# A change to a kernel

A Trainium2 kernel in Tile for eight cores. Each change is traced through the code before it is run; then its result is given, and at the end why.

## The inputs

From the reference program:

~~~python
kernel_name = 'mk_seq_postln_d1_jaxref_r8_2de4f1'
_drawn_inputs = setup_float32
def setup_float32(seed: int=0):
    np.random.seed(seed)
    _w = jnp.asarray
    def _L0_attn_setup():
        import jax, jax.numpy as jnp
        import numpy as np
        B, S, D = (8, 512, 128)
        H, DK, DV, L = (8, 64, 64, 32)
        key = jax.random.key(0)
        ks = jax.random.split(key, 6)
        x = jax.random.normal(ks[0], (B, S, D), dtype=jnp.float32)
        sd = 1.0 / np.sqrt(D)
        Wq = jax.random.normal(ks[1], (D, H * DK), dtype=jnp.float32) * sd
        Wk = jax.random.normal(ks[2], (D, H * DK), dtype=jnp.float32) * sd
        Wv = jax.random.normal(ks[3], (D, H * DV), dtype=jnp.float32) * sd
        betas = jax.random.normal(ks[4], (1, H, 1, DV), dtype=jnp.float32)
        Wo = jax.random.normal(ks[5], (H * DV, D), dtype=jnp.float32) * (1.0 / np.sqrt(H * DV))
        return {'x': x, 'Wq': Wq, 'Wk': Wk, 'Wv': Wv, 'betas': betas, 'Wo': Wo}
    _L0_attn_in = _L0_attn_setup()
    def _L0_ffn_setup():
        import jax, jax.numpy as jnp
        import numpy as np
        B, S, H, F, E = (4, 256, 128, 512, 8)
        key = jax.random.key(0)
        ks = jax.random.split(key, 8)
        s = 1.0 / np.sqrt(H)
        sf = 1.0 / np.sqrt(F)
        return {'x': jax.random.normal(ks[0], (B, S, H), jnp.float32), 'wr': jax.random.uniform(ks[1], (H, E), jnp.float32, -s, s), 'br': jax.random.uniform(ks[2], (E,), jnp.float32, -s, s), 'w1': jax.random.uniform(ks[3], (E, H, F), jnp.float32, -s, s), 'b1': jax.random.uniform(ks[4], (E, F), jnp.float32, -s, s), 'w2': jax.random.uniform(ks[5], (E, F, H), jnp.float32, -sf, sf), 'b2': jax.random.uniform(ks[6], (E, H), jnp.float32, -sf, sf)}
    _L0_ffn_in = _L0_ffn_setup()
    _d = {'L0_attn_x': _L0_attn_in['x'], 'L0_attn_Wq': _L0_attn_in['Wq'], 'L0_attn_Wk': _L0_attn_in['Wk'], 'L0_attn_Wv': _L0_attn_in['Wv'], 'L0_attn_betas': _L0_attn_in['betas'], 'L0_attn_Wo': _L0_attn_in['Wo'], 'L0_ffn_wr': _L0_ffn_in['wr'], 'L0_ffn_br': _L0_ffn_in['br'], 'L0_ffn_w1': _L0_ffn_in['w1'], 'L0_ffn_b1': _L0_ffn_in['b1'], 'L0_ffn_w2': _L0_ffn_in['w2'], 'L0_ffn_b2': _L0_ffn_in['b2']}
    _x0 = _d['L0_attn_x']
    _d['L0_attn_x'] = jax.random.normal(jax.random.fold_in(jax.random.key(0), 1), (1, 2048, 128), dtype=_x0.dtype)
    del _x0
    return _d
def setup_float32(seed=0):
    import zlib
    import numpy as np
    out = dict(_drawn_inputs(seed))
    spreads = {}
    factors = {'L0_ffn_b1': 3.144}
    for name, (base, spread) in spreads.items():
        noise = np.random.default_rng([zlib.crc32(name.encode()), seed]).standard_normal(out[name].shape)
        drawn = base * np.exp(spread * noise) if base else spread * noise
        out[name] = jnp.asarray(drawn.astype(out[name].dtype))
    for name, factor in factors.items():
        out[name] = (out[name] * factor).astype(out[name].dtype)
    return out
def setup_inputs():
    return {k: jnp.asarray(v).astype(jnp.bfloat16) for k, v in setup_float32(0).items()}
~~~

## The kernel

This version passes the check below.

~~~python
import numpy as np
import ml_dtypes
import concourse.bass as bass
from concourse import mybir
BF = mybir.dt.bfloat16
F32 = mybir.dt.float32
U32 = mybir.dt.uint32
AF = mybir.ActivationFunctionType
ALU = mybir.AluOpType
AX = mybir.AxisListType
def input_shard_spec():
    return {"L0_attn_x": (None, ("core_a", "core_b", "hbm"), None)}
def _consts():
    p = np.arange(128)
    ident = np.eye(128, dtype=np.float32)
    cen = np.concatenate([ident - 1.0 / 128.0, np.zeros((128, 8), np.float32), np.full((128, 4), 1.0 / 128.0, np.float32)], axis=1)
    ktab = np.where(p[:, None, None] == p[None, None, :], np.arange(8, dtype=np.float32)[None, :, None], 99.0)
    ktab = np.broadcast_to(ktab, (128, 8, 128)).reshape(128, 1024)
    iota = np.broadcast_to(np.arange(128, dtype=np.float32)[None, :], (128, 128))
    z0 = np.zeros((128, 4, 65), np.float32)
    z0[:, :, 64] = 1.0 / 64.0
    win = np.zeros((128, 15, 128), np.float32)
    win[:, 8:] = ident[:, None, :]
    bf = ml_dtypes.bfloat16
    misc = np.concatenate([cen, z0.reshape(128, 260), iota], axis=1)
    return ident.astype(bf), misc.astype(bf), ktab.astype(bf), win.reshape(128, 1920).astype(bf)
def kernel(tc, ins, outs):
    nc = tc.nc
    x, out = ins["L0_attn_x"], outs[0]
    c_id, c_misc, c_k, c_win = _consts()
    d_id = nc.inline_tensor(c_id, name="cst_id")
    d_misc = nc.inline_tensor(c_misc, name="cst_misc")
    d_k = nc.inline_tensor(c_k, name="cst_k")
    d_win = nc.inline_tensor(c_win, name="cst_win")
    PE = nc.tensor
    V = nc.vector
    S = nc.scalar
    G = nc.gpsimd
    SY = nc.sync
    with tc.sbuf_pool(name="sb", bufs=1) as sb, tc.psum_pool(name="ps", bufs=1) as ps, tc.manual_schedule():
        PS = ps.tile([128, 4096], F32, offset=0, name="PS")
        def R(b, c0, n):
            return PS[:, b * 512 + c0:b * 512 + c0 + n]
        def RB(b, c0, n):
            return R(b, c0, n // 2).bitcast(BF)
        def R2(b, c0, n):
            return PS[:, b * 512:b * 512 + 1024].rearrange("p (r f) -> p r f", r=2)[:, :, c0:c0 + n]
        def T(shape, name, dt=BF):
            return sb.tile(shape, dt, name=name)
        def T2(shape, name, dt=BF):
            return [sb.tile(shape, dt, name=f"{name}{t}") for t in range(2)]
        xt = T([128, 2, 128], "xt")
        wq = T([128, 512], "wq")
        wk = T([128, 512], "wk")
        wv = T([128, 512], "wv")
        wo = T([128, 4, 128], "wo")
        bet = T([128, 4], "bet")
        wr = T([128, 8], "wr")
        brb = T([128, 8], "brb")
        w1 = T([128, 8, 512], "w1")
        w2 = T([128, 8, 512], "w2")
        b1p = T([128, 512], "b1p")
        b2p = T([128, 128], "b2p")
        idt = T([128, 128], "idt")
        misc = T([128, 528], "misc")
        ktab = T([128, 1024], "ktab")
        dg = T([128, 8, 128], "dg")
        ident = idt[:]
        cen = misc[:, 0:128]
        cmat = misc[:, 0:136]
        z0 = misc[:, 140:400]
        iota = misc[:, 400:528]
        SY.dma_start(out=xt[:], in_=x[0].rearrange("(t p) f -> p t f", p=128))
        S.dma_start(out=idt[:], in_=d_id[:, :])
        SY.dma_start(out=wk[:], in_=ins["L0_attn_Wk"][:, :])
        S.dma_start(out=wv[:], in_=ins["L0_attn_Wv"][:, :])
        SY.dma_start(out=wq[:], in_=ins["L0_attn_Wq"][:, :])
        SY.dma_start(out=bet[:], in_=ins["L0_attn_betas"][0, :, 0, :].rearrange("(c r) d -> (r d) c", r=2))
        SY.dma_start(out=wo[:], in_=ins["L0_attn_Wo"][:, :].rearrange("(c p) f -> p c f", p=128))
        SY.dma_start(out=wr[:], in_=ins["L0_ffn_wr"][:, :])
        SY.dma_start(out=misc[:], in_=d_misc[:, :])
        S.preload_act_table_set("natural_log_exp_and_others")
        inv = T([128, 128], "inv")
        zer = T([128, 260], "zer")
        vg = T2([128, 8, 65], "vg")
        V.memset(inv[:], 1.0 / 128.0)
        ones = T([128, 128], "ones")
        V.memset(ones[:], 1.0)
        V.memset(zer[:], 0.0)
        for t in range(2):
            V.memset(vg[t][:, :, 64:65], 1.0)
        pid = G.partition_id()
        G.dma_start(out=dg[:].rearrange("p a b -> p (a b)"), in_=d_win[:, bass.ds(pid * 128, 1024)])
        G.memset(b1p[:], 0.0)
        G.memset(b2p[:], 0.0)
        SY.dma_start(out=ktab[:], in_=d_k[:, :])
        SY.dma_start(out=brb[:], in_=ins["L0_ffn_br"][:].partition_broadcast(128))
        SY.dma_start(out=b1p[0:8, :], in_=ins["L0_ffn_b1"][:, :])
        SY.dma_start(out=b2p[0:8, :], in_=ins["L0_ffn_b2"][:, :])
        w1d = ins["L0_ffn_w1"][:, :, :].rearrange("e d f -> d e f")
        w2d = ins["L0_ffn_w2"][:, :, :].rearrange("e (p c) h -> p e (c h)", c=4)
        ones4 = ones[:].unsqueeze(1).to_broadcast([128, 4, 128])
        def fill(b, n):
            for _ in range(n):
                PE.matmul(R(b, 0, 512).rearrange("p (a f) -> p a f", a=4), inv[:], ones4, start=True, stop=True)
        def addone(b):
            PE.matmul(R(b, 0, 512).rearrange("p (a f) -> p a f", a=4), inv[:], ones4, start=True, stop=False, skip_group_check=True)
        TK = [slice(0, 128), slice(128, 256)]
        def f4(ap):
            return ap.rearrange("p (a f) -> p a f", a=4)
        fill(7, 3)
        addone(2)
        addone(3)
        for t in range(2):
            PE.transpose(RB(0, 64 * t, 128), xt[:, t, :], ident)
        xT = T([128, 256], "xT")
        V.tensor_copy(xT[:], RB(0, 0, 256))
        sk = T2([128, 512], "sk")
        ek = T2([128, 512], "ek")
        for t in range(2):
            PE.matmul(R(2 + t, 0, 512), xT[:, TK[t]], wk[:], start=False, stop=True, skip_group_check=True)
        for t in range(2):
            PE.matmul(R(4 + t, 0, 512), xT[:, TK[t]], wv[:], start=True, stop=True)
        def v3(t):
            return R(4 + t, 0, 512).rearrange("p (h d) -> p h d", h=8)
        for t in range(2):
            S.activation(ek[t][:], R(2 + t, 0, 512), AF.Exp, bias=-1.0)
            V.scalar_tensor_tensor(sk[t][:], ek[t][:], 1.0, R(2 + t, 0, 512), ALU.min, ALU.max)
        for t in range(2):
            S.activation(vg[t][:, :, 0:64], v3(t), AF.Copy)
        kT = T2([128, 4, 128], "kT")
        qT = T2([128, 4, 128], "qT")
        eq = T2([128, 4, 128], "eq")
        sqT = T2([128, 4, 128], "sqT")
        def proj_k(t):
            for pr in range(4):
                PE.matmul(R(1, pr * 128, 128), wk[:, pr * 128:pr * 128 + 128], xT[:, TK[t]], start=True, stop=True)
        def proj_q(t):
            addone(0)
            for pr in range(4):
                PE.matmul(R(0, pr * 128, 128), wq[:, pr * 128:pr * 128 + 128], xT[:, TK[t]], start=False, stop=(pr == 3), skip_group_check=True)
        def copy_k(t):
            S.activation(kT[t][:], f4(R(1, 0, 512)), AF.Copy)
        def copy_q(t):
            S.activation(qT[t][:], f4(R(0, 0, 512)), AF.Copy, bias=-1.0)
        def exp_q(t):
            S.activation(eq[t][:], f4(R(0, 0, 512)), AF.Exp, bias=-1.0)
        def sq(t):
            V.scalar_tensor_tensor(sqT[t][:], eq[t][:], 1.0, f4(R(0, 0, 512)), ALU.min, ALU.max)
        proj_k(0)
        proj_q(0)
        copy_k(0)
        copy_q(0)
        exp_q(0)
        gt2 = T([128, 2, 4], "gt2", F32)
        gate = gt2[:, 0]
        gat1 = gt2[:, 1]
        clo = T([128, 8], "clo")
        woT = T([128, 4, 128], "woT")
        wof = T([128, 4, 128], "wof", F32)
        wsm = T([128, 4, 9], "wsm", F32)
        ohf = T2([128, 8], "ohf", F32)
        woat = T([128, 2, 4, 136], "woat")
        wolt = T([128, 2, 4, 8], "wolt")
        grt = T([128, 2, 4, 8], "grt", F32)
        woa = [woat[:, 0], woat[:, 1]]
        wol = [wolt[:, 0], wolt[:, 1]]
        def gates():
            S.activation(gate, bet[:], AF.Exp, scale=-1.0)
        def gates2(i):
            if i == 0:
                V.tensor_scalar(gate, gate, 1.0, None, ALU.add)
            elif i == 1:
                V.reciprocal(gate, gate)
            else:
                V.tensor_scalar(gat1, gate, -1.0, 1.0, ALU.mult, ALU.add)
        def wo_tr():
            for c in range(4):
                PE.transpose(RB(7, 64 * c, 128), wo[:, c, :], ident)
        def wr_mm():
            PE.matmul(R(6, 260, 8), cen, wr[:], start=True, stop=True)
        def wr_hi():
            V.tensor_copy(misc[:, 128:136], R(6, 260, 8))
        def wr_lo():
            V.tensor_tensor(clo[:], R(6, 260, 8), misc[:, 128:136], ALU.subtract)
        def wo_copy():
            S.activation(woT[:], RB(7, 0, 512).rearrange("p (a f) -> p a f", a=4), AF.Copy)
        def wo_mul():
            for c in range(4):
                o = R(6, 272 + c * 16, 9)
                PE.matmul(o, woT[:, c, :], misc[:, 128:137], start=True, stop=False, skip_group_check=True)
                PE.matmul(o[:, 0:8], woT[:, c, :], clo[:], start=False, stop=True, skip_group_check=True)
        def wo_f():
            S.activation(wsm[:], R(6, 272, 64).rearrange("p (a f) -> p a f", a=4)[:, :, 0:9], AF.Copy)
        def wo_gate():
            G.tensor_tensor(wof[:], wo[:], wsm[:, :, 8:9].to_broadcast([128, 4, 128]), ALU.subtract)
            G.tensor_tensor(woa[1][:, :, 0:128], wof[:], gat1.unsqueeze(2).to_broadcast([128, 4, 128]), ALU.mult)
            for k in range(2):
                G.tensor_tensor(grt[:, k], wsm[:, :, 0:8], gt2[:, k].unsqueeze(2).to_broadcast([128, 4, 8]), ALU.mult)
            G.tensor_copy(woat[:, :, :, 128:136], grt[:])
            G.tensor_tensor(wolt[:], grt[:], woat[:, :, :, 128:136], ALU.subtract)
            G.tensor_tensor(woa[0][:, :, 0:128], wof[:], gate.unsqueeze(2).to_broadcast([128, 4, 128]), ALU.mult)
        def hs(h):
            return slice(64 * (h % 2), 64 * (h % 2) + 64)
        def tot():
            for h in range(8):
                f = 65 * (h // 2)
                for t in range(2):
                    PE.matmul(R(6, f, 65)[hs(h), :], sk[t][:, h * 64:h * 64 + 64], vg[t][:, h, :], start=(t == 0), stop=(t == 1))
        def tot0():
            for h in range(8):
                PE.matmul(R(7, 65 * (h // 2), 65)[hs(h), :], sk[0][:, h * 64:h * 64 + 64], vg[0][:, h, :], start=True, stop=True)
        tb = T([128, 260], "tb")
        t0b = T([128, 4, 65], "t0b")
        every = T([128, 8, 260], "every")
        fin = T2([128, 128], "fin")
        allo = T2([128, 8, 128], "allo")
        def scores(t):
            for pr in range(4):
                for s in range(4):
                    for par in range(2):
                        r = slice(64 * par, 64 * par + 64)
                        q0 = slice(32 * s, 32 * s + 32)
                        PE.matmul(R(4 + par, 128 * t + 32 * pr, 32)[q0, :], qT[t][r, pr, q0], kT[t][r, pr, q0], start=True, stop=True)
        stb = T2([128, 4, 3, 65], "stb")
        sbk = (2, 1)
        def states(t):
            for s in (3, 2, 1):
                for h in range(8):
                    pr = h // 2
                    PE.matmul(R(sbk[t] + pr // 2, 195 * (pr % 2) + 65 * (s - 1), 65)[hs(h), :], sk[t][0:32 * s, h * 64:h * 64 + 64], vg[t][0:32 * s, h, :], start=True, stop=True)
        def copy_states(t, half, e):
            o = stb[t][:, 2 * half:2 * half + 2].rearrange("p a s f -> p (a s f)")
            i = R(sbk[t] + half, 0, 390)
            if e == "A":
                S.activation(o, i, AF.Copy)
            else:
                V.tensor_copy(o, i)
        mx = T2([128, 2, 4], "mx", F32)
        sd = T2([128, 2, 4, 32], "sd", F32)
        P = T2([128, 2, 4, 32], "P")
        Pn = T2([128, 2, 4, 32], "Pn")
        PT = T2([128, 2, 4, 32], "PT")
        sm = T2([128, 2, 4], "sm", F32)
        def sm_max(t):
            v = R2(4, 128 * t, 128).rearrange("p r (a k) -> p r a k", a=4)
            V.tensor_reduce(mx[t][:], v, AX.X, ALU.max)
        def sm_sub(t):
            v = R2(4, 128 * t, 128).rearrange("p r (a k) -> p r a k", a=4)
            V.tensor_tensor(sd[t][:], v, mx[t][:].unsqueeze(3).to_broadcast([128, 2, 4, 32]), ALU.subtract)
        def sm_exp(t):
            S.activation(P[t][:], sd[t][:], AF.Exp, scale=0.125)
        def sm_sum(t):
            V.tensor_reduce(sm[t][:], P[t][:], AX.X, ALU.add)
        def sm_rec(t):
            V.reciprocal(sm[t][:], sm[t][:])
        def sm_mul(t, e):
            e.tensor_tensor(Pn[t][:], P[t][:], sm[t][:].unsqueeze(3).to_broadcast([128, 2, 4, 32]), ALU.mult)
        def sm_tr(t):
            V.transpose(PT[t][:].rearrange("p r a k -> p (r a k)"), Pn[t][:].rearrange("p r a k -> p (r a k)"))
        asT = T2([128, 4, 4, 32], "asT")
        def seg_att(t):
            for h in range(8):
                for s in range(4):
                    r = slice(32 * s, 32 * s + 32)
                    PE.matmul(R(4 + s, 384 + 32 * (h // 2), 32)[hs(h), :], vg[t][r, h, 0:64], PT[t][r, h % 2, h // 2, :], start=True, stop=True)
        def copy_as(t, halves=(0, 1)):
            for half in halves:
                i = PS[:, (4 + 2 * half) * 512:(6 + 2 * half) * 512].rearrange("p (s f) -> p s f", s=2)[:, :, 384:512].rearrange("p s (c q) -> p s c q", c=4)
                S.activation(asT[t][:, :, 2 * half:2 * half + 2].rearrange("p c s q -> p s c q"), i, AF.Copy)
        nbk = ((3, 7), (4, 5))
        def nv(t, par, c0=0, n=260):
            return R(nbk[t][par], c0, n)
        def nv2(t):
            b0, b1 = nbk[t]
            v = PS[:].rearrange("p (b f) -> p b f", b=8)[:, b0:b1 + 1:b1 - b0, 0:260]
            return v.rearrange("p r (a k) -> p r a k", a=4)
        def mem_local(t):
            for par in range(2):
                r = slice(64 * par, 64 * par + 64)
                if t == 0:
                    PE.matmul(nv(t, par), sqT[t][r, 0, :], zer[r, :], start=True, stop=False, skip_group_check=True)
                else:
                    for pr in range(4):
                        PE.matmul(nv(t, par, 65 * pr, 65), sqT[t][r, pr, :], t0b[r, pr, :], start=(pr == 0), stop=False, skip_group_check=True)
            for pr in range(4):
                for s in (1, 2, 3):
                    for par in range(2):
                        r = slice(64 * par, 64 * par + 64)
                        q0 = slice(32 * s, 32 * s + 32)
                        PE.matmul(nv(t, par, 65 * pr, 65)[q0, :], sqT[t][r, pr, q0], stb[t][r, pr, s - 1, :], start=False, stop=False, skip_group_check=True)
        mp = T([128, 4, 65], "mp")
        def prior():
            PE.matmul(R(6, 0, 260), ident, z0, start=True, stop=False)
            for r8 in range(8):
                PE.matmul(R(6, 0, 260), dg[:, 7 - r8, :], every[:, r8, :], start=False, stop=(r8 == 7))
        def mem_prior(t):
            for pr in range(4):
                for par in range(2):
                    r = slice(64 * par, 64 * par + 64)
                    PE.matmul(nv(t, par, 65 * pr, 65), sqT[t][r, pr, :], mp[r, pr, :], start=False, stop=(pr == 3), skip_group_check=True)
        att = T2([128, 4, 2, 64], "att")
        rm = T2([128, 2, 4], "rm", F32)
        am = T2([128, 4, 128], "am")
        jk = T2([128, 128], "jk")
        var = T2([128, 1], "var", F32)
        rstd = T2([128, 1], "rstd", F32)
        lg = T2([128, 8], "lg", F32)
        x1 = T2([128, 128], "x1")
        m8 = T2([128, 8], "m8", F32)
        i8 = T2([128, 8], "i8", U32)
        fi = T2([128, 1], "fi", F32)
        D = T2([128, 1024], "D")
        oh = T2([128, 128], "oh")
        ohT = T2([128, 128], "ohT")
        xm = T2([128, 8, 128], "xm")
        def att_rec(t):
            v = nv2(t)
            V.reciprocal(rm[t][:], v[:, :, :, 64])
        def att_mul(t):
            v = nv2(t)
            V.tensor_tensor(att[t][:].rearrange("p a r d -> p r a d"), v[:, :, :, 0:64], rm[t][:].unsqueeze(3).to_broadcast([128, 2, 4, 64]), ALU.mult)
        def rp(t):
            return R(0, 136 * t, 136)
        def proj_early(t):
            r = rp(t)
            PE.matmul(r, xT[:, TK[t]], cmat, start=True, stop=False, skip_group_check=True)
            PE.matmul(r[:, 128:136], xT[:, TK[t]], clo[:], start=False, stop=False, skip_group_check=True)
            for c in range(4):
                a = asT[t][:, c].rearrange("p s q -> p (s q)")
                PE.matmul(r, a, woa[1][:, c, :], start=False, stop=False, skip_group_check=True)
                PE.matmul(r[:, 128:136], a, wol[1][:, c, :], start=False, stop=False, skip_group_check=True)
        def att_tr(t):
            for c in range(4):
                PE.transpose(RB(6, 64 * c, 128), att[t][:, c].rearrange("p b d -> p (b d)"), ident)
        def copy_am(t, i, e):
            o, p = am[t][:, 2 * i:2 * i + 2], RB(6, 128 * i, 256).rearrange("p (a f) -> p a f", a=2)
            if e == "A":
                S.activation(o, p, AF.Copy)
            else:
                V.tensor_copy(o, p)
        def proj_late(t):
            for c in range(4):
                PE.matmul(rp(t), am[t][:, c, :], woa[0][:, c, :], start=False, stop=False, skip_group_check=True)
                PE.matmul(rp(t)[:, 128:136], am[t][:, c, :], wol[0][:, c, :], start=False, stop=(c == 3), skip_group_check=True)
        def n1_sq(t):
            S.activation(jk[t][:], rp(t)[:, 0:128], AF.Square, scale=float(128 ** -0.5), accum_out=var[t][:])
        def n1_rs(t):
            S.activation(var[t][:], var[t][:], AF.Ln, bias=1e-5)
            S.activation(rstd[t][:], var[t][:], AF.Exp, scale=-0.5)
        def n1_x(t):
            S.activation(x1[t][:], rp(t)[:, 0:128], AF.Copy, scale=rstd[t][:])
        def rd_lg(t):
            V.scalar_tensor_tensor(lg[t][:], rp(t)[:, 128:136], rstd[t][:, 0:1], brb[:], ALU.mult, ALU.add)
        def rd_max(t):
            V.max(m8[t][:], lg[t][:])
        def rd_idx(t):
            V.max_index(i8[t][:], m8[t][:], lg[t][:])
        def rd_fi(t):
            V.tensor_copy(fi[t][:], i8[t][:, 0:1])
        def rd_D(t, i):
            V.tensor_scalar(D[t][:, 512 * i:512 * i + 512], ktab[:, 512 * i:512 * i + 512], fi[t][:, 0:1], None, ALU.is_equal)
        def rd_oh(t):
            V.tensor_scalar(oh[t][:], iota, fi[t][:, 0:1], None, ALU.is_equal)
            V.tensor_scalar(ohf[t][:], iota[:, 0:8], fi[t][:, 0:1], None, ALU.is_equal)
        xbk = (2, 0)
        def route_mm(t, i):
            PE.matmul(R(xbk[t] + i, 0, 512), x1[t][:], D[t][:, 512 * i:512 * i + 512], start=True, stop=True)
        def route_oh(t):
            PE.matmul(R(6, 256, 128), oh[t][:], ident, start=True, stop=True)
        def copy_xm(t, i, e):
            o, p = xm[t][:, 4 * i:4 * i + 4, :], f4(R(xbk[t] + i, 0, 512))
            if e == "A":
                S.activation(o, p, AF.Copy)
            else:
                V.tensor_copy(o, p)
        def copy_oh(t):
            V.tensor_copy(ohT[t][:], R(6, 256, 128))
        w1v = w1[:].rearrange("p e (f c) -> p e c f", c=4)
        b1v = b1p[:].rearrange("p (f c) -> p c f", c=4)
        w2v = w2[:].rearrange("p e (c h) -> p e c h", c=4)
        g = T2([128, 4, 128], "g")
        hbk = (4, 6)
        def up(t, i):
            for k in range(2):
                fc = 2 * i + k
                o = R(hbk[t] + i, 128 * k, 128)
                for e in range(8):
                    PE.matmul(o, w1v[:, e, fc, :], xm[t][:, e, :], start=(e == 0), stop=False)
                PE.matmul(o, b1v[:, fc, :], ohT[t][:], start=False, stop=True)
        def gelu(t, i):
            S.activation(g[t][:, 2 * i:2 * i + 2, :], R(hbk[t] + i, 0, 256).rearrange("p (a f) -> p a f", a=2), AF.Gelu)
        ym = T2([128, 8, 128], "ym")
        ybk = (2, 0)
        def rs(t):
            return R(4 + t, 0, 128)
        def res(t):
            PE.matmul(rs(t), ident, x1[t][:], start=True, stop=False, skip_group_check=True)
            PE.matmul(rs(t), ohT[t][:], b2p[:], start=False, stop=False, skip_group_check=True)
        def yloc(t, e):
            if t == 1 and e >= 6:
                return 6, 128 * (e - 6)
            return ybk[t] + e // 4, 128 * (e % 4)
        def down(t, e0, n):
            b, c = yloc(t, e0)
            for fc in range(4):
                PE.matmul(R(b, c, 128 * n), g[t][:, fc, :], w2v[:, e0:e0 + n, fc, :], start=(fc == 0), stop=(fc == 3))
        def mask_v(t, e0, n):
            b, c = yloc(t, e0)
            V.tensor_tensor(ym[t][:, e0:e0 + n, :], R(b, c, 128 * n).rearrange("p (a f) -> p a f", a=n), oh[t][:, e0:e0 + n].unsqueeze(2).to_broadcast([128, n, 128]), ALU.mult)
        def mask_s(t, e):
            S.activation(ym[t][:, e, :], R(*yloc(t, e), 128), AF.Copy, scale=ohf[t][:, e:e + 1])
        def esum(t, e0, n):
            for k in range(e0, e0 + n):
                PE.matmul(rs(t), ident, ym[t][:, k, :], start=False, stop=(k == 7), skip_group_check=True)
        st6 = T2([128, 6], "st6", F32)
        mv = T2([128, 2], "mv", F32)
        lv = T2([128, 1], "lv", F32)
        r2 = T2([128, 1], "r2", F32)
        def n2_st(t):
            V.bn_stats(st6[t][:], rs(t))
            V.bn_aggr(mv[t][:], st6[t][:])
        def n2_rs(t):
            S.activation(lv[t][:], mv[t][:, 1:2], AF.Ln, bias=1e-5)
            S.activation(r2[t][:], lv[t][:], AF.Exp, scale=-0.5)
        def n2_out(t):
            V.tensor_scalar(fin[t][:], rs(t), mv[t][:, 0:1], r2[t][:, 0:1], ALU.subtract, ALU.mult)
        with tc.collective(replica_groups=[list(range(8))], shared_outs=[every[:], allo[0][:], allo[1][:]], sems=3) as cc:
            def gather(t):
                inc = cc.remote_dma_broadcast_einops(allo[t][:], fin[t][:], remote_sem=cc.sems[1 + t], repeat="R p f -> S p R f")
                cc.wait_inc(cc.sems[1 + t], inc, acquire=[allo[t][:]])
            def store(t):
                SY.dma_start(out=out[0].rearrange("(r u p) f -> p u r f", r=8, u=2, p=128)[:, t], in_=allo[t][:])
            wo_tr()
            gates()
            tot()
            tbi = V.tensor_copy(tb[:], R(6, 0, 260))
            inc = cc.remote_dma_broadcast_einops(every[:], tb[:], remote_sem=cc.sems[0], repeat="R p f -> S p R f")
            cc.wait_inc(cc.sems[0], inc, acquire=[every[:]])
            for di in (SY.dma_start(out=w1[:, 0:4], in_=w1d[:, 0:4]),
                       SY.dma_start(out=w1[:, 4:8], in_=w1d[:, 4:8]),
                       SY.dma_start(out=w2[:, 0:4], in_=w2d[:, 0:4]),
                       SY.dma_start(out=w2[:, 4:8], in_=w2d[:, 4:8])):
                tc.add_manual_dep(di.ins, tbi.ins.name, mybir.DependencyInfo(mybir.DependencyClass.Sync, mybir.DependencyReason.DATA), reason="after exchange")
            wr_mm()
            proj_k(1)
            scores(0)
            sm_max(0)
            wr_hi()
            gates2(0)
            states(0)
            wo_copy()
            sm_sub(0)
            wr_lo()
            gates2(1)
            copy_states(0, 0, "A")
            tot0()
            sm_exp(0)
            sq(0)
            wo_mul()
            copy_states(0, 1, "A")
            gates2(2)
            sm_sum(0)
            wo_f()
            copy_k(1)
            wo_gate()
            proj_q(1)
            sm_rec(0)
            sm_mul(0, V)
            copy_q(1)
            prior()
            exp_q(1)
            sm_tr(0)
            V.tensor_copy(mp[:].rearrange("p a f -> p (a f)"), R(6, 0, 260))
            scores(1)
            sm_max(1)
            S.activation(t0b[:], f4(R(7, 0, 260)), AF.Copy)
            mem_local(0)
            states(1)
            copy_states(1, 0, "A")
            sm_sub(1)
            mem_prior(0)
            att_rec(0)
            copy_states(1, 1, "A")
            att_mul(0)
            sm_exp(1)
            seg_att(0)
            copy_as(0)
            sq(1)
            fill(2, 2)
            att_tr(0)
            copy_am(0, 0, "A")
            sm_sum(1)
            copy_am(0, 1, "V")
            proj_early(0)
            proj_late(0)
            n1_sq(0)
            sm_rec(1)
            sm_mul(1, G)
            mem_local(1)
            mem_prior(1)
            n1_rs(0)
            att_rec(1)
            att_mul(1)
            rd_lg(0)
            n1_x(0)
            fill(2, 3)
            sm_tr(1)
            rd_max(0)
            seg_att(1)
            rd_idx(0)
            copy_as(1)
            att_tr(1)
            rd_fi(0)
            rd_D(0, 0)
            copy_am(1, 0, "A")
            copy_am(1, 1, "A")
            proj_early(1)
            route_mm(0, 0)
            rd_D(0, 1)
            route_mm(0, 1)
            proj_late(1)
            rd_oh(0)
            route_oh(0)
            copy_xm(0, 0, "A")
            n1_sq(1)
            copy_xm(0, 1, "V")
            copy_oh(0)
            n1_rs(1)
            up(0, 0)
            rd_lg(1)
            n1_x(1)
            rd_max(1)
            rd_idx(1)
            rd_fi(1)
            S.preload_act_table_set("gelu_and_others")
            rd_D(1, 0)
            rd_D(1, 1)
            rd_oh(1)
            gelu(0, 0)
            route_mm(1, 0)
            route_mm(1, 1)
            route_oh(1)
            copy_xm(1, 0, "V")
            copy_xm(1, 1, "V")
            copy_oh(1)
            up(0, 1)
            gelu(0, 1)
            up(1, 0)
            gelu(1, 0)
            up(1, 1)
            gelu(1, 1)
            S.preload_act_table_set("natural_log_exp_and_others")
            res(0)
            res(1)
            down(0, 0, 4)
            mask_v(0, 0, 4)
            down(0, 4, 4)
            mask_v(0, 4, 4)
            esum(0, 0, 4)
            down(1, 0, 4)
            esum(0, 4, 4)
            mask_v(1, 0, 2)
            mask_s(1, 2)
            mask_s(1, 3)
            n2_st(0)
            down(1, 4, 2)
            mask_v(1, 4, 2)
            n2_rs(0)
            down(1, 6, 2)
            esum(1, 0, 4)
            n2_out(0)
            gather(0)
            mask_v(1, 6, 1)
            mask_s(1, 7)
            esum(1, 4, 4)
            n2_st(1)
            n2_rs(1)
            n2_out(1)
            gather(1)
            store(0)
            store(1)
~~~

## The check

Each version is built for the chip and then run in the instruction-level simulator with its race detector on. The run must end, and the outputs must be finite and agree with the reference within bounds. A version can fail by a data race, a semaphore race, a deadlock, NaN or inf, wrong values, a read of memory that it has not written, or a refusal by the build. The simulator fills memory that was never written with NaN and refuses most reads of bytes that still belong to an earlier tile. Tile gives a tile its slot at its first write; tiles of one tag take their slots in the order in which the code first writes them, while other ready work may be reordered; a deadlock over slots is found when the kernel is built. The race detector takes semaphore waits and drains, with what follows from them, as order. Queue order serves between TensorE's matmuls and transposes, except in the row-tile case below; on another engine it does not order a compute instruction's write after an earlier compute instruction's read, whatever the distance. It also counts as data races, when nothing orders them, two engines on one PSUM bank and 32-partition quadrant, reads included; two matmuls from different row tiles of one tiling mode into one bank and quadrant; and two Pool instructions in which different Q7 cores both read or both write the same 16 partitions, the cores being counted from each operand's start partition. A wait on an engine's compute instruction covers its earlier compute instructions. Most reads of SBUF or PSUM bytes last written under another tensor's name are refused, padding included.

## Change 1, to the kernel above

~~~diff
--- before.py
+++ after.py
@@ -147,6 +147,10 @@
             S.activation(eq[t][:], f4(R(0, 0, 512)), AF.Exp, bias=-1.0)
         def sq(t):
             V.scalar_tensor_tensor(sqT[t][:], eq[t][:], 1.0, f4(R(0, 0, 512)), ALU.min, ALU.max)
+        eqm = T([128, 4, 128], "eqm")
+        def sq_pool(t):
+            G.tensor_scalar(eqm[:], eq[t][:], 1.0, None, ALU.min)
+            G.scalar_tensor_tensor(sqT[t][:], qT[t][:], 1.0, eqm[:], ALU.add, ALU.max)
         proj_k(0)
         proj_q(0)
         copy_k(0)
@@ -259,16 +263,20 @@
         def sm_tr(t):
             V.transpose(PT[t][:].rearrange("p r a k -> p (r a k)"), Pn[t][:].rearrange("p r a k -> p (r a k)"))
         asT = T2([128, 4, 4, 32], "asT")
+        abk = ((1, 2, 3, 7), (0, 1, 2, 3))
         def seg_att(t):
             for h in range(8):
                 for s in range(4):
                     r = slice(32 * s, 32 * s + 32)
-                    PE.matmul(R(4 + s, 384 + 32 * (h // 2), 32)[hs(h), :], vg[t][r, h, 0:64], PT[t][r, h % 2, h // 2, :], start=True, stop=True)
-        def copy_as(t, halves=(0, 1)):
-            for half in halves:
-                i = PS[:, (4 + 2 * half) * 512:(6 + 2 * half) * 512].rearrange("p (s f) -> p s f", s=2)[:, :, 384:512].rearrange("p s (c q) -> p s c q", c=4)
-                S.activation(asT[t][:, :, 2 * half:2 * half + 2].rearrange("p c s q -> p s c q"), i, AF.Copy)
-        nbk = ((3, 7), (4, 5))
+                    PE.matmul(R(abk[t][s], 32 * (h // 2), 32)[hs(h), :], vg[t][r, h, 0:64], PT[t][r, h % 2, h // 2, :], start=True, stop=True)
+        def copy_as(t, half):
+            b0, b1 = abk[t][2 * half:2 * half + 2]
+            bs = PS[:].rearrange("p (b f) -> p b f", b=8)
+            for k, i in ((0, bs[:, b0:b1 + 1:b1 - b0, 0:128]),) if b1 > b0 else ((0, bs[:, b0:b0 + 1, 0:128]), (1, bs[:, b1:b1 + 1, 0:128])):
+                n = i.shape[1]
+                s0 = 2 * half + k
+                S.activation(asT[t][:, :, s0:s0 + n].rearrange("p c s q -> p s c q"), i.rearrange("p s (c q) -> p s c q", c=4), AF.Copy)
+        nbk = ((3, 6), (4, 5))
         def nv(t, par, c0=0, n=260):
             return R(nbk[t][par], c0, n)
         def nv2(t):
@@ -290,9 +298,10 @@
                         q0 = slice(32 * s, 32 * s + 32)
                         PE.matmul(nv(t, par, 65 * pr, 65)[q0, :], sqT[t][r, pr, q0], stb[t][r, pr, s - 1, :], start=False, stop=False, skip_group_check=True)
         mp = T([128, 4, 65], "mp")
-        def prior():
-            PE.matmul(R(6, 0, 260), ident, z0, start=True, stop=False)
-            for r8 in range(8):
+        def prior(rs8):
+            if 0 in rs8:
+                PE.matmul(R(6, 0, 260), ident, z0, start=True, stop=False)
+            for r8 in rs8:
                 PE.matmul(R(6, 0, 260), dg[:, 7 - r8, :], every[:, r8, :], start=False, stop=(r8 == 7))
         def mem_prior(t):
             for pr in range(4):
@@ -321,7 +330,7 @@
             v = nv2(t)
             V.tensor_tensor(att[t][:].rearrange("p a r d -> p r a d"), v[:, :, :, 0:64], rm[t][:].unsqueeze(3).to_broadcast([128, 2, 4, 64]), ALU.mult)
         def rp(t):
-            return R(0, 136 * t, 136)
+            return R(7 if t == 0 else 4, 0, 136)
         def proj_early(t):
             r = rp(t)
             PE.matmul(r, xT[:, TK[t]], cmat, start=True, stop=False, skip_group_check=True)
@@ -363,44 +372,44 @@
         def rd_oh(t):
             V.tensor_scalar(oh[t][:], iota, fi[t][:, 0:1], None, ALU.is_equal)
             V.tensor_scalar(ohf[t][:], iota[:, 0:8], fi[t][:, 0:1], None, ALU.is_equal)
-        xbk = (2, 0)
+        xbk = ((2, 3), (0, 7))
         def route_mm(t, i):
-            PE.matmul(R(xbk[t] + i, 0, 512), x1[t][:], D[t][:, 512 * i:512 * i + 512], start=True, stop=True)
+            PE.matmul(R(xbk[t][i], 0, 512), x1[t][:], D[t][:, 512 * i:512 * i + 512], start=True, stop=True)
         def route_oh(t):
-            PE.matmul(R(6, 256, 128), oh[t][:], ident, start=True, stop=True)
+            PE.matmul(R(1, 0, 128), oh[t][:], ident, start=True, stop=True)
         def copy_xm(t, i, e):
-            o, p = xm[t][:, 4 * i:4 * i + 4, :], f4(R(xbk[t] + i, 0, 512))
+            o, p = xm[t][:, 4 * i:4 * i + 4, :], f4(R(xbk[t][i], 0, 512))
             if e == "A":
                 S.activation(o, p, AF.Copy)
             else:
                 V.tensor_copy(o, p)
         def copy_oh(t):
-            V.tensor_copy(ohT[t][:], R(6, 256, 128))
+            V.tensor_copy(ohT[t][:], R(1, 0, 128))
         w1v = w1[:].rearrange("p e (f c) -> p e c f", c=4)
         b1v = b1p[:].rearrange("p (f c) -> p c f", c=4)
         w2v = w2[:].rearrange("p e (c h) -> p e c h", c=4)
         g = T2([128, 4, 128], "g")
-        hbk = (4, 6)
+        hbk = ((5, 6), (2, 3))
         def up(t, i):
             for k in range(2):
                 fc = 2 * i + k
-                o = R(hbk[t] + i, 128 * k, 128)
+                o = R(hbk[t][i], 128 * k, 128)
                 for e in range(8):
                     PE.matmul(o, w1v[:, e, fc, :], xm[t][:, e, :], start=(e == 0), stop=False)
                 PE.matmul(o, b1v[:, fc, :], ohT[t][:], start=False, stop=True)
         def gelu(t, i):
-            S.activation(g[t][:, 2 * i:2 * i + 2, :], R(hbk[t] + i, 0, 256).rearrange("p (a f) -> p a f", a=2), AF.Gelu)
+            S.activation(g[t][:, 2 * i:2 * i + 2, :], R(hbk[t][i], 0, 256).rearrange("p (a f) -> p a f", a=2), AF.Gelu)
         ym = T2([128, 8, 128], "ym")
-        ybk = (2, 0)
+        ybk = ((5, 6), (0, 7))
         def rs(t):
-            return R(4 + t, 0, 128)
+            return R(4 if t == 0 else 1, 0, 128)
         def res(t):
             PE.matmul(rs(t), ident, x1[t][:], start=True, stop=False, skip_group_check=True)
             PE.matmul(rs(t), ohT[t][:], b2p[:], start=False, stop=False, skip_group_check=True)
         def yloc(t, e):
             if t == 1 and e >= 6:
-                return 6, 128 * (e - 6)
-            return ybk[t] + e // 4, 128 * (e % 4)
+                return 2, 128 * (e - 6)
+            return ybk[t][e // 4], 128 * (e % 4)
         def down(t, e0, n):
             b, c = yloc(t, e0)
             for fc in range(4):
@@ -442,74 +451,78 @@
                        SY.dma_start(out=w2[:, 0:4], in_=w2d[:, 0:4]),
                        SY.dma_start(out=w2[:, 4:8], in_=w2d[:, 4:8])):
                 tc.add_manual_dep(di.ins, tbi.ins.name, mybir.DependencyInfo(mybir.DependencyClass.Sync, mybir.DependencyReason.DATA), reason="after exchange")
-            wr_mm()
             proj_k(1)
             scores(0)
             sm_max(0)
-            wr_hi()
-            gates2(0)
+            sq_pool(0)
             states(0)
             wo_copy()
+            wr_mm()
+            proj_q(1)
             sm_sub(0)
+            tot0()
+            wr_hi()
+            sm_exp(0)
+            gates2(0)
+            copy_states(0, 0, "V")
             wr_lo()
-            gates2(1)
-            copy_states(0, 0, "A")
-            tot0()
-            sm_exp(0)
-            sq(0)
             wo_mul()
             copy_states(0, 1, "A")
-            gates2(2)
+            gates2(1)
             sm_sum(0)
             wo_f()
+            gates2(2)
+            wo_gate()
             copy_k(1)
-            wo_gate()
-            proj_q(1)
             sm_rec(0)
             sm_mul(0, V)
             copy_q(1)
-            prior()
+            sm_tr(0)
+            S.activation(t0b[:], f4(R(7, 0, 260)), AF.Copy)
+            prior(range(0, 4))
             exp_q(1)
-            sm_tr(0)
-            V.tensor_copy(mp[:].rearrange("p a f -> p (a f)"), R(6, 0, 260))
             scores(1)
             sm_max(1)
-            S.activation(t0b[:], f4(R(7, 0, 260)), AF.Copy)
+            prior(range(4, 8))
+            sm_sub(1)
+            seg_att(0)
+            V.tensor_copy(mp[:].rearrange("p a f -> p (a f)"), R(6, 0, 260))
+            copy_as(0, 0)
+            sm_exp(1)
+            copy_as(0, 1)
             mem_local(0)
+            mem_prior(0)
+            sm_sum(1)
+            att_rec(0)
+            sm_rec(1)
+            fill(5, 2)
+            att_mul(0)
+            sm_mul(1, G)
             states(1)
+            sq(1)
             copy_states(1, 0, "A")
-            sm_sub(1)
-            mem_prior(0)
-            att_rec(0)
+            fill(5, 1)
+            att_tr(0)
+            proj_early(0)
+            copy_am(0, 1, "V")
+            copy_am(0, 0, "A")
             copy_states(1, 1, "A")
-            att_mul(0)
-            sm_exp(1)
-            seg_att(0)
-            copy_as(0)
-            sq(1)
-            fill(2, 2)
-            att_tr(0)
-            copy_am(0, 0, "A")
-            sm_sum(1)
-            copy_am(0, 1, "V")
-            proj_early(0)
+            sm_tr(1)
             proj_late(0)
             n1_sq(0)
-            sm_rec(1)
-            sm_mul(1, G)
             mem_local(1)
             mem_prior(1)
             n1_rs(0)
-            att_rec(1)
-            att_mul(1)
+            seg_att(1)
             rd_lg(0)
             n1_x(0)
-            fill(2, 3)
-            sm_tr(1)
+            att_rec(1)
             rd_max(0)
-            seg_att(1)
+            att_mul(1)
+            copy_as(1, 0)
             rd_idx(0)
-            copy_as(1)
+            copy_as(1, 1)
+            fill(1, 2)
             att_tr(1)
             rd_fi(0)
             rd_D(0, 0)
@@ -519,10 +532,10 @@
             route_mm(0, 0)
             rd_D(0, 1)
             route_mm(0, 1)
+            copy_xm(0, 0, "A")
             proj_late(1)
             rd_oh(0)
             route_oh(0)
-            copy_xm(0, 0, "A")
             n1_sq(1)
             copy_xm(0, 1, "V")
             copy_oh(0)
@@ -537,10 +550,10 @@
             rd_D(1, 0)
             rd_D(1, 1)
             rd_oh(1)
-            gelu(0, 0)
             route_mm(1, 0)
             route_mm(1, 1)
             route_oh(1)
+            gelu(0, 0)
             copy_xm(1, 0, "V")
             copy_xm(1, 1, "V")
             copy_oh(1)
~~~

### Trace

1. Hunks in order.
- `eqm` (bf16 [128,4,128], 1024 bytes per partition) and `sq_pool` are added: two Pool operations giving sqT[t].
- `seg_att` and `copy_as` move to banks `abk = ((1,2,3,7),(0,1,2,3))`, columns 0:128. `copy_as` now takes one half. `nbk` becomes ((3,6),(4,5)).
- `prior` takes a range of `r8`.
- `rp` becomes bank 7 for t=0 and bank 4 for t=1.
- `xbk` is ((2,3),(0,7)), `route_oh` and `copy_oh` use bank 1, `hbk` is ((5,6),(2,3)), `ybk` is ((5,6),(0,7)), `rs` is bank 4 or 1, and `yloc` sends e>=6 of t=1 to bank 2.
- The issue list is reordered, the fills go to banks 5 and 1, and `copy_xm(0,0)` and `gelu(0,0)` move.

2. `sq_pool(0)`: does it compute the old value? Bank 0 held q+1, so the old result was max(min(exp q,1), q+1). Now `eqm = min(eq,1)`, then `max(qT + 1.0, eqm)`, with qT[0] = q from `copy_q` (bias -1.0). For q=2 both give 3; for q=-1 both give 0.368. The only difference is one more bf16 rounding of q.
All operands are SBUF, as the Trainium skill's PSUM page requires by barring GpSimd from PSUM. eq[0] and qT[0] are written by `exp_q(0)` and `copy_q(0)` before the block. Both Pool operations start at partition 0 over 128 partitions, so each Q7 core reads the eqm partitions it wrote itself. The skill does not say whether Pool takes scalar_tensor_tensor; that stays a small build risk.

3. `copy_as` slices. t=0 half 0 gives `bs[:, 1:3:1]`, banks 1,2. Half 1 gives `bs[:, 3:8:4]`, banks 3,7. t=1 gives 0:2 and 2:4. `b1 > b0` holds in all four cases, so the loop makes one trip with n=2, s0=0 or 2. Both sides are [128,2,4,32]. `nv2(0)` slices 3:7:3, banks 3,6, matching `nv`. Both old call forms `copy_as(0)` and `copy_as(1)` are gone from the list, as is `prior()`.

4. Row tiles: can two land in one bank? `seg_att` has s=0..3 at rows 0,32,64,96, each s in its own bank for both t. `scores` and the memory matmuls give each 64-row half its own bank: 4/5, 3/6 and 4/5.
`states` with K=32 uses row 0 in banks 2,3 (t=0) and 1,2 (t=1), with 64 columns as in `seg_att`. `seg_att(0)` puts row 32 in bank 2, but `copy_states(0,0,"V")` reads there in between, and the overlapping write must wait for that read, which waited for states. Bank 3 has `copy_states(0,1,"A")` between. `states(1)` in bank 2 follows `copy_as(0,0)`, and `seg_att(1)` row 32 in bank 1 follows `copy_states(1,0,"A")`. TensorE queue order is not relied on here.

5. Early part, bank by bank. `proj_k(1)` takes bank 1 after `copy_k(0)`. `proj_q(1)` takes bank 0 after `copy_q(0)` and `exp_q(0)`; the old reader `sq(0)` is gone. Bank 0 must then survive until `sq(1)`: the PE writes between are tot0 (7), wo_mul (6), prior (6), scores (4,5), seg_att(0) (1,2,3,7), the memory matmuls (3,6), fill (5) and states(1) (1,2). None touches bank 0.
`wr_mm` writes bank 6 columns 260:268 after `tb` was copied; `wr_hi` and `wr_lo` both read before `wo_mul` writes. `wo_mul` follows `wo_copy` and `wr_lo`. `tot0` in bank 7 follows `wo_copy`. Gate stages 0,1,2 all precede `wo_gate`.

6. Is the split prior still one sum? `prior(range(0,4))` does z0 with start=True, then r8=0..3. `scores(1)` writes banks 4 and 5 only. `prior(range(4,8))` has no 0, so no restart; r8=4..7 adds and 7 stops. `wo_f` has read bank 6 first. The `mp` copy follows the final matmul in program order, and bank 6 is rewritten only by `mem_local(0)` after that copy.

7. Memory matmuls. For t=0 the zer matmul with start=True clears and sets columns 0:260 on all quadrants of banks 3 and 6, so later adds have a base of 0. Bank 3 follows `copy_as(0,1)`; t0b was taken from bank 7 before `seg_att(0)` overwrote it. For t=1 in banks 4,5, pr=0 clears the bank including bits set by the fills; pr=1..3 then overwrite on clear bits, and states and prior add. `fill(5,2)` follows `sm_sub(1)`, the last reader of scores(1) in bank 5. `sq(1)` and both copies of stb[1] precede `mem_local(1)`.

8. Projection. `att_tr(0)` writes bank 6 after `att_mul(0)`. `proj_early(0)` opens bank 7 after `copy_as(0,1)` and finishes in `proj_late(0)` with no other bank 7 matmul between. Its asT, woa[1] and wol[1] are written earlier. A transpose clears the bank's bits, but that is bank 6, not 7.
`seg_att(1)` in 0,1,2,3 follows `sq(1)`, both state copies and `att_mul(0)`; `sm_tr(1)` precedes it. `proj_early(1)` opens bank 4 after `att_mul(1)`; before `proj_late(1)` only route_mm in banks 2,3 intervenes.

9. Routing and FFN. Banks 2,3 follow `copy_as(1,1)`. `route_oh(0)` in bank 1 follows `fill(1,2)`, which nothing reads. up(0) in 5 follows `att_mul(1)`, in 6 follows `copy_am(1,1)`. `route_mm(1)` in 0 follows `copy_as(1,0)`, in 7 follows `n1_x(0)` and `rd_lg(0)`. `route_oh(1)` follows `copy_oh(0)`. up(1) in 2,3 follows both copy_xm(0) reads.

10. Tail: could a start=True clear an open residual? `res(0)` opens bank 4 after `n1_x(1)`; `res(1)` opens bank 1 after `copy_oh(1)`. The down banks are 5,6 for t=0, and 0, 7 and 2 for t=1. None is 4 or 1. down(0) follows both gelu(0) reads; down(1,0,4) and down(1,4,2) follow the copy_xm(1) reads; down(1,6,2) in bank 2 follows `gelu(1,0)`. mask_v(1,6,1) reads (2,0) and mask_s(1,7) reads (2,128), matching down(1,6,2).

11. Two engines on one bank: V and ACT share bank 6 in copy_am, bank 7 in rd_lg/n1_x(0), bank 4 in rd_lg/n1_x(1), and banks 0 and 2 in the masks. All lie in the one tensor `PS`, and Tile serializes same-bank pairs of two engines within a tensor. Issue order alone is not the argument.

12. Waiting cycles: the added Pool work follows the exchange but needs only eq and qT from before it, while each core's send in that exchange reads only `tb`. No send depends on `sq_pool`. The gathers keep their semaphores and order. The 1024-byte growth is small.

13. Weighing: no fault was found. The riskiest new access is `seg_att(0)` writing other row tiles into banks 2 and 3 after `states(0)`; the two copy_states(0) reads close it. The remaining doubt is the Pool scalar_tensor_tensor at build time. The forecast is a pass.

Verdict before the run: it passes the check (chance of passing: 85 in 100).

### Result

The version was refused by the build.

~~~text
ValueError: I-337: Engine Pool is invalid for TensorScalarPtr instruction. Must be DVE. A scalar_tensor_tensor runs only on the Vector engine (DVE), and the compiler refuses the program. Use nc.vector.scalar_tensor_tensor
~~~

## Trying a fix

The build message I-337 says that a scalar_tensor_tensor, which becomes a TensorScalarPtr instruction, runs only on the Vector engine and is invalid on Pool. The change's `sq_pool` issues one there: `G.scalar_tensor_tensor(sqT[t][:], qT[t][:], 1.0, eqm[:], ALU.add, ALU.max)`, called by `sq_pool(0)`. Steps 2 and 13 left exactly this open as a build risk. It is the only `G.scalar_tensor_tensor` in the version; the others are issued through `V`. Moving it to `V` would build, but would give up the change's aim of forming sqT[0] on Pool. A repair must therefore supply max(qT + 1, eqm) in instructions that Pool takes: an add of the constant 1.0, then a two-tensor maximum. The add can land in `sqT[t]` itself, so no tile is added.

~~~diff
--- before.py
+++ after.py
@@ -151,5 +151,6 @@
         def sq_pool(t):
             G.tensor_scalar(eqm[:], eq[t][:], 1.0, None, ALU.min)
-            G.scalar_tensor_tensor(sqT[t][:], qT[t][:], 1.0, eqm[:], ALU.add, ALU.max)
+            G.tensor_scalar(sqT[t][:], qT[t][:], 1.0, None, ALU.add)
+            G.tensor_tensor(sqT[t][:], sqT[t][:], eqm[:], ALU.max)
         proj_k(0)
         proj_q(0)
~~~

The refused instruction is gone and Pool keeps the work. Rounding q+1 to bf16 before the maximum gives the same result as rounding afterwards, since eqm is already bf16. The in-place maximum uses identical access patterns from partition 0, so each Q7 core stays on its own partitions, and Tile orders the three operations. The remaining risk is a refusal of Pool's tensor_scalar or maximum, or a later fault that the build refusal hid; the bank tracing found none. Chance of passing: 86 in 100.

The patched version was refused by the build.

~~~text
AssertionError: tensor_tensor on nc.gpsimd: max with in0 dt.bfloat16, in1 dt.bfloat16 and out dt.bfloat16 has no Pool-engine datapath: with a floating-point out the Pool engine runs only pow, or add, subtract and mult on floating-point inputs (neuron-cc: NCC_IBIR766 "the Pool engine only supports pow/add/subtract/mult for float TensorTensor", or NCC_IXCG966 / NCC_IXCG083 when in0 is a 32- or 64-bit integer); use nc.vector.tensor_tensor
~~~

### A second try, on top of the first

The first fault is gone: the message no longer names scalar_tensor_tensor. The patch fell short, because the second half of its replacement, `G.tensor_tensor(sqT[t][:], sqT[t][:], eqm[:], ALU.max)`, asks Pool for a two-tensor maximum. In a `tensor_tensor` with a bfloat16 out the Pool engine runs only pow, add, subtract and mult; in0, in1 and out are all bfloat16 here. The value needs no such maximum. For q > 0, max(q + 1, min(exp q, 1)) is q + 1; for q <= 0 it is exp q, since exp q is never below q + 1. Both cases equal max(q, 0) + min(exp q, 1). The repair clamps qT at 0.0 with a constant, the form the `eqm` line already uses for its minimum, and joins the two tensors with an add, which the message allows.

~~~diff
--- before.py
+++ after.py
@@ -151,6 +151,6 @@
         def sq_pool(t):
             G.tensor_scalar(eqm[:], eq[t][:], 1.0, None, ALU.min)
-            G.tensor_scalar(sqT[t][:], qT[t][:], 1.0, None, ALU.add)
-            G.tensor_tensor(sqT[t][:], sqT[t][:], eqm[:], ALU.max)
+            G.tensor_scalar(sqT[t][:], qT[t][:], 0.0, None, ALU.max)
+            G.tensor_tensor(sqT[t][:], sqT[t][:], eqm[:], ALU.add)
         proj_k(0)
         proj_q(0)
~~~

Both constant forms of tensor_scalar stand before the refused line, so min and add with an immediate got past the build's call check; max with an immediate is the same kind. The add of two bf16 tensors is on the message's list. The values match apart from bf16 rounding near q = 0, within what the change already brought. What remains is a fault later in the reordered list, hidden so far by the refusals; the bank tracing shows none. Chance of passing: 86 in 100.

The patched version passed the check.

The run confirms that the build takes both constant forms of `tensor_scalar` and the bfloat16 add on Pool, and that the reordered list passes behind them; it was not run on a chip. The patch cures the fault and gives up no part of the change: `sqT[0]` is still formed on Pool. The first try's call for "a two-tensor maximum" as an instruction that Pool takes was false, as its own run showed. The printed code shows no other place to mend.

## Why change 1 failed

An engine accepts an instruction by its form, its operation and its dtypes, as well as by the memory that its operands lie in; the two rules for Pool that decided here come from the build's messages. Before the change `sq(0)` ran on the Vector engine, and the arithmetic left on Pool was subtract and mult by `tensor_tensor`.

On a chip. The build refuses this version, so no program exists and nothing reaches a chip.

The trace in hindsight. Step 2 reached the very line and asked whether Pool takes the instruction, then put it down as "a small build risk", and step 13 left it as "remaining doubt". Only the value, the memory space, the earlier writes of eq[0] and qT[0] and the Q7 core ownership were checked there, so a decisive question stayed open and was priced as small.

The printed code gave a hint, not proof: `sq` and `rd_lg` issue the instruction as `V.scalar_tensor_tensor`, while every Pool compute call in the passing kernel is `memset`, `tensor_tensor` or `tensor_copy`. A first use of a form on Pool deserved more weight than a forecast of 85 allowed. The first try met the same trap one level down: `tensor_tensor` was in use on Pool, but its maximum was not. Rewriting the value as max(q, 0) + min(exp q, 1) leaves only an add between the two tensors.

Step 13 ranked `seg_att(0)` as the riskiest access, although step 4 had closed it. The patched version keeps the reordered list, and step 5's reading that `sq(0)` no longer reads bank 0 holds for it too.

Step 12's "No send depends on `sq_pool`" is true only of the exchange of `tb`: `gather(0)` sends `fin[0]`, which is computed from `sqT[0]` by way of `mem_local(0)`. This has no part in either refusal.

To carry over. When a change moves an operation to Pool, check that the engine takes that exact instruction with that operation and dtype, not only that its operands are in SBUF: `scalar_tensor_tensor` is accepted on the Vector engine alone, and a floating-point `tensor_tensor` on Pool may add, subtract, multiply or take a power, but not a maximum.
